# A change to a kernel

A Trainium2 kernel in raw Bass. Each change is traced through the code before it is run; then its result is given, and at the end why.

## The inputs

From the reference program:

~~~python
kernel_name = 'mk_decoder_postln_d1_seqx_r8_3f331e'
~~~

The reference program's inputs, by name, type and shape:

~~~text
x: float32 [4, 512, 128]
ctx_768: float32 [4, 77, 96]
L0_attn_w_x: float32 [128, 128]
L0_attn_b_x: float32 [128]
L0_attn_w_y: float32 [128, 128]
L0_attn_b_y: float32 [128]
L0_attn_conv_w: float32 [4, 128]
L0_attn_conv_b: float32 [128]
L0_attn_gi_w: float32 [128, 128]
L0_attn_gi_b: float32 [128]
L0_attn_ga_w: float32 [128, 128]
L0_attn_ga_b: float32 [128]
L0_attn_a_param: float32 [128]
L0_xattn_Wq: float32 [128, 128]
L0_xattn_bq: float32 [128]
L0_xattn_Wk: float32 [96, 128]
L0_xattn_bk: float32 [128]
L0_xattn_Wv: float32 [96, 128]
L0_xattn_bv: float32 [128]
L0_xattn_Wo: float32 [128, 128]
L0_xattn_bo: float32 [128]
L0_ffn_fc1_A: float32 [32, 128, 64]
L0_ffn_fc1_B: float32 [32, 64, 512]
L0_ffn_fc2_A: float32 [32, 512, 64]
L0_ffn_fc2_B: float32 [32, 64, 128]
L0_ffn_fc1_logits: float32 [32]
L0_ffn_fc2_logits: float32 [32]
~~~

## The kernel

This version passes the check below. Parts that the changes do not touch are left out, as marked.

~~~python
from contextlib import ExitStack
import numpy as np
import concourse.bass as bass
from concourse import mybir
ALU = mybir.AluOpType
ACT = mybir.ActivationFunctionType
F32 = mybir.dt.float32
F32R = mybir.dt.float32r
AX_X = mybir.AxisListType.X
P = 128
B, T, D = 4, 512, 128
TPB = T // P
NT = B * TPB
M, DC = 77, 96
H = 16
HD = D // H
HH = H // 2
HALF = HH * M
NG = H // 4
QUAD = 4 * M
RT = -(-HALF // P)
PADW = RT * P
VC = HD + 1
NP_, R, F = 32, 64, 512
KT = NP_ * R // P
FT = F // P
TW = 4
C_GATE = 8.0
CLAMP = 10000.0
SCALE = float(HD) ** -0.5
EPS = 1e-5
V_CW, V_BX, V_BY, V_CB, V_GIB, V_GAB, V_AP, V_BQ, V_BO, V_BQS = 0, 4, 5, 6, 7, 8, 9, 10, 11, 12
V_N = V_BQS + NG
W_X, W_Y, W_GI, W_GA, W_Q, W_O, W_QS = range(7)
W_N = W_QS + NG
def build(nc, xT, vecs, wpack, kvpack, logits, a1T, b1, a2T, b2, ident, hmask, vmask, out):
    with ExitStack() as ctx:
        def sb(name, shape, dt=F32):
            return ctx.enter_context(nc.sbuf_tensor(name, shape, dt))
        def sem(name):
            return ctx.enter_context(nc.semaphore(name))
# ... lines 42 to 49 left out
        x2n = aa[:].rearrange("p b (t d) -> p (b t) d", d=D)
        x2T = yy
# ... lines 52 to 54 left out
        idn = sb("idn", [P, P])
# ... lines 56 to 62 left out
        a1 = sb("a1", [P, KT, D])
# ... lines 64 to 66 left out
        w1 = sb("w1", [P, F])
        w2 = sb("w2", [P, FT, D])
# ... lines 69 to 78 left out
        oT = late[0:HH * VC, H * M + 4 * PADW:H * M + 4 * PADW + 2 * P]
        mx = sb("mx", [P, H])
        mc = sb("mc", [P, H])
        rden = sb("rden", [P, 2, H])
        st = sb("st", [P, 2, TPB, 6])
        mv = sb("mv", [P, 2, TPB, 2])
        ve = sb("ve", [P, 2, TPB])
        rs = sb("rs", [P, 2, TPB])
        nb = sb("nb", [P, 2, TPB])
        st3 = sb("st3", [P, TPB, 6])
        mv3 = sb("mv3", [P, TPB, 2])
        ve3 = sb("ve3", [P, TPB])
        rs3 = sb("rs3", [P, TPB])
        mhalf = sb("mhalf", [P, TPB])
        ot = a1[:, 0:2 * TPB].rearrange("p (s t) d -> p s t d", t=TPB)
        rr = a1[:, 2 * TPB:3 * TPB]
        on = a1[:, 3 * TPB:3 * TPB + 2]
        onT = a1[:, 3 * TPB + 2:4 * TPB]
        hT = b1s[:, 0:2 * FT].rearrange("p (s f) t -> p s f t", f=FT)
        ps = ctx.enter_context(nc.psum_tensor("ps", [P, 8, 512], F32))
        bank = [ps[:, i, :] for i in range(8)]
        flat = ps[:].rearrange("p a c -> p (a c)")
        SC = flat[:, 0:H * M]
        PT = flat[:, 3 * 512:3 * 512 + PADW]
        OB, MB, FB = bank[5], bank[6], bank[7]
        HC = HH * VC
        KPS = ps[:, 4:4 + NG - 1, :]
        AT, AN, TA = OB[0:HC, 0:2 * P], FB[:, 0:H * VC], FB[:, 256:256 + P]
        ld = {n: sem(f"ld_{n}") for n in ("vec", "x0", "x1", "x2", "x3", "w", "w2", "kv", "lg", "a1",
                                          "b1a", "b1b", "b2", "a2a", "a2b", "id", "hm", "vm")}
        s_const = sem("const_ready")
        s_abs = sem("abs_a_param")
        s_sp_e = sem("softplus_exp")
        s_sp_l = sem("softplus_ln")
        s_nsp = sem("neg_softplus_ready")
        s_lmax = sem("logit_max")
        s_lexp = sem("logit_exp")
        s_wsel = sem("primitive_weights")
# ... lines 117 to 163 left out
        s_pt = sem("turned_probs_ready")
        s_ot = sem("attention_channel_major")
        s_ots = sem("attention_in_sbuf")
        s_o = sem("attention_token_major")
        s_on = sem("attention_normed")
        s_ontps = sem("attention_turned")
        s_ont = sem("turned_attention_ready")
        s_rps = sem("r2_in_psum")
        s_var = sem("variance_ready")
        s_rstd = sem("rstd_ready")
        s_x2n = sem("ln2_ready")
        s_x2tps = sem("ln2_turned")
        s_x2t = sem("ln2_channel_major")
        s_hps = sem("hidden_in_psum")
        s_h = sem("hidden_ready")
        s_fps = sem("ffn_in_psum")
        s_r3 = sem("r3_ready")
        s_out = sem("output_ready")
        s_st = [sem(f"output_stored_{i}") for i in range(B)]
        s_var3 = sem("variance3_ready")
        s_rstd3 = sem("rstd3_ready")
        s_gin = sem("gated_input")
        s_pad = sem("probs_padding_zeroed")
        s_st2 = sem("ln2_statistics")
        s_dve = sem("vector_step")
        s_pool = sem("pool_step")
        block = ctx.enter_context(nc.Block())
        Q0_BANKS = (0, 1, 2, 6)
        Y_BANKS = (2, 3, 7, 1)
        @block.sync
        def _(sp):
            sp.dma_start(w[:, 0:2], wpack[:, 0:2]).then_inc(ld["w"], 16)
            sp.dma_start(xc[:, 0], xT[:, 0]).then_inc(ld["x0"], 16)
            sp.dma_start(vec[:], vecs).then_inc(ld["vec"], 16)
            sp.dma_start(lg[:], logits.partition_broadcast(P)).then_inc(ld["lg"], 16)
            for b in range(1, B):
                sp.dma_start(xc[:, b], xT[:, b]).then_inc(ld[f"x{b}"], 16)
            sp.dma_start(kvp[:], kvpack).then_inc(ld["kv"], 16)
            sp.dma_start(w[:, 2:], wpack[:, 2:]).then_inc(ld["w2"], 16)
            sp.dma_start(vm[:], vmask).then_inc(ld["vm"], 16)
            sp.dma_start(a1[:], a1T).then_inc(ld["a1"], 16)
            sp.dma_start(hm[:], hmask).then_inc(ld["hm"], 16)
            sp.dma_start(b1s[:, 0:KT // 2], b1[:, 0:KT // 2]).then_inc(ld["b1a"], 16)
            sp.dma_start(b2s[:], b2).then_inc(ld["b2"], 16)
            sp.dma_start(idn[:], ident).then_inc(ld["id"], 16)
            sp.dma_start(b1s[:, KT // 2:], b1[:, KT // 2:]).then_inc(ld["b1b"], 16)
            sp.dma_start(a2[:, 0:KT // 2], a2T[:, 0:KT // 2]).then_inc(ld["a2a"], 16)
            sp.dma_start(a2[:, KT // 2:], a2T[:, KT // 2:]).then_inc(ld["a2b"], 16)
            for b in range(1, B):
                sp.wait_ge(s_qh, b)
                sp.wait_ge(s_ql, b)
                if b >= 2:
                    sp.wait_ge(s_sps, TPB * (b - 1))
                for i, part in enumerate((qh, qh, ql, ql)):
                    for g in range(NG):
                        sp.dma_start(qs[32 * i:32 * i + 32, b % 2, g].bitcast(F32),
                                     part[32 * g:32 * g + 32, b].bitcast(F32)).then_inc(s_qs[b % 2], 16)
            for b in range(B):
                sp.wait_ge(s_out, b + 1)
                sp.dma_start(out[b].rearrange("(t p) d -> p t d", p=P), ot[:, b % 2]).then_inc(s_st[b], 16)
            for b in range(B):
                sp.wait_ge(s_st[b], 16)
        @block.tensor
        def _(pe):
            mm = nc.tensor.matmul
            def branch_x(b):
                pe.wait_ge(ld[f"x{b}"], 16)
                if b >= 2:
                    pe.wait_ge(s_x1, b - 1)
                mm(bank[b % 2], w[:, W_X], xc[:, b], start=True, stop=True).then_inc(s_x1ps, 1)
            def branch_y(b):
                if b == 3:
                    pe.wait_ge(s_x1, 4)
                mm(bank[Y_BANKS[b]], w[:, W_Y], xc[:, b], start=True, stop=True).then_inc(s_yps, 1)
            pe.wait_ge(ld["w"], 16)
            for b in range(2):
# ... lines 240 to 259 left out
            def gates(b):
                pe.wait_ge(s_x2, b + 1)
                if b == 0:
                    pe.wait_ge(ld["w2"], 16)
                    pe.wait_ge(s_x1, B)
                if b == 1:
                    pe.wait_ge(s_y, B)
                if b >= 2:
                    pe.wait_ge(s_gx, b - 1)
                mm(bank[b % 2], w[:, W_GI], x2[:, b], start=True, stop=True).then_inc(s_gxps, 1)
                if b == 0:
                    pe.wait_ge(s_y, 2)
                if b >= 2:
                    pe.wait_ge(s_ga, b - 1)
                mm(bank[2 + b % 2], w[:, W_GA], x2[:, b], start=True, stop=True).then_inc(s_gaps, 1)
            def values(b):
                if b == 0:
                    pe.wait_ge(s_kl, 1)
                if b >= 2:
                    pe.wait_ge(s_vhat, b - 1)
                for i in range(RT):
                    at = (i * P) % M
                    o = bank[5 + b % 2][:, i * D:(i + 1) * D] if i < RT - 1 else bank[4][:, b * D:(b + 1) * D]
                    last = mm(o, ctxr[:, b, at:at + P], wv, start=True, stop=True)
                last.then_inc(s_vps, 1)
            def compose_w1(lo, hi):
                for k in range(lo, hi):
                    if k == 0:
                        pe.wait_ge(s_a1w, 1)
                        pe.wait_ge(s_y, B)
                    if k % (KT // 2) == 0:
                        pe.wait_ge(ld["b1a" if k == 0 else "b1b"], 16)
                    last = mm(FB, a1[:, k], b1s[:, k], start=(k == 0), stop=(k == KT - 1))
                    if k == KT - 1:
                        last.then_inc(s_w1ps, 1)
            def compose_w2(lo, hi):
                for n in range(lo, hi):
                    j, k = divmod(n, KT)
                    if n == 0:
                        pe.wait_ge(s_w1, 1)
                        pe.wait_ge(s_b2w, 1)
                    if j == 0 and k % (KT // 2) == 0:
                        pe.wait_ge(ld["a2a" if k == 0 else "a2b"], 16)
                    last = mm(FB[:, j * D:(j + 1) * D], a2[:, k, j * P:(j + 1) * P], b2s[:, k],
                              start=(k == 0), stop=(k == KT - 1))
                    if n == FT * KT - 1:
                        last.then_inc(s_w2ps, 1)
# ... lines 307 to 319 left out
            def turn_ln1(b):
                pe.wait_ge(s_x1n, b + 1)
                if b == 0:
                    pe.wait_ge(s_vhat, B)
                if b >= 1:
                    pe.wait_ge(s_x1t, b)
                for i in range(TPB):
                    last = nc.tensor.transpose(OB[:, i * P:(i + 1) * P], x1n[:, b * TPB + i], idn[:])
                last.then_inc(s_x1tps, 1)
            def stack_q0():
                pe.wait_ge(s_x1t, 1)
                pe.wait_ge(s_gx, B)
                pe.wait_ge(s_ga, B)
                for g in range(NG):
                    mm(bank[Q0_BANKS[g]], w[:, W_QS + g], x2[:, 0], start=True, stop=True).then_inc(s_q0ps, 1)
            def project_q(b):
                pe.wait_ge(s_x1t, b + 1)
                if b == 1:
                    pe.wait_ge(s_q0l, NG)
                else:
                    pe.wait_ge(s_ql, b - 1)
                mm(MB, w[:, W_Q], x2[:, b], start=True, stop=True).then_inc(s_qps, 1)
            gates(0)
            gates(1)
# ... lines 344 to 358 left out
            def scores(t):
                b = t // TPB
                if t == 0:
                    pe.wait_ge(s_q0h, NG)
                    pe.wait_ge(s_q0l, NG)
                elif t % TPB == 0:
                    pe.wait_ge(s_qs[b % 2], 16 * 4 * NG * (2 if b == 3 else 1))
                if t % TPB == 0:
                    pe.wait_ge(s_ks, b + 1)
                if t >= 1:
                    pe.wait_ge(s_z, t)
                for g in range(NG):
                    lo = g * QUAD
                    while lo < (g + 1) * QUAD:
                        hi = min((g + 1) * QUAD, (lo // 512 + 1) * 512)
                        last = mm(SC[:, lo:hi], qs[:, b % 2, g, (t % TPB) * P:(t % TPB + 1) * P],
                                  ks[:, b, g, lo - g * QUAD:hi - g * QUAD], start=True, stop=True)
                        lo = hi
                last.then_inc(s_sps, 1)
            def turn_probs(t, f):
                n = 2 * t + f
                pe.wait_ge(s_p, n + 1)
                if n == 0:
                    pe.wait_ge(s_x1n, B)
                    pe.wait_ge(s_pad, 1)
                else:
                    pe.wait_ge(s_pt, n)
                for i in range(RT):
                    last = nc.tensor.transpose(PT[:, i * P:(i + 1) * P], pb[:, f, i * P:(i + 1) * P], idn[:])
                last.then_inc(s_ptps, 1)
            def weigh_values(t, f):
                pe.wait_ge(s_pt, 2 * t + f + 1)
                if t == 0 and f == 0:
                    pe.wait_ge(s_x1t, B)
                    pe.wait_ge(s_ones, 1)
                if t >= 1 and f == 0:
                    pe.wait_ge(s_ots, t)
                for i in range(RT):
                    last = mm(AT[:, f * P:(f + 1) * P], vhat[:, t // TPB, f, i].rearrange("p h c -> p (h c)"),
                              ptb[:, f, i * P:(i + 1) * P], start=(i == 0), stop=(i == RT - 1))
                last.then_inc(s_ot, 1)
            def turn_back(t):
                if t == 0:
                    pe.wait_ge(s_w2, 1)
                else:
                    pe.wait_ge(s_ont, t)
                pe.wait_ge(s_ots, t + 1)
                for f in range(2):
                    last = nc.tensor.transpose(AN[:, f * HC:(f + 1) * HC], oT[:, f * P:(f + 1) * P], idn[0:HC, 0:HC])
                last.then_inc(s_o, 1)
            def turn_attention(t):
                pe.wait_ge(s_on, t + 1)
                nc.tensor.transpose(TA, on[:, t % 2], idn[:]).then_inc(s_ontps, 1)
            def project(t):
                c = slice((t % TPB) * P, (t % TPB + 1) * P)
                pe.wait_ge(s_ont, t + 1)
                if t == 0:
                    pe.wait_ge(s_ql, B - 1)
                    pe.wait_ge(s_x1b, B)
                else:
                    pe.wait_ge(s_x2n, t)
                pe.wait_ge(s_ont, t + 1)
                mm(MB[:, 0:P], xc[:, t // TPB, c], idn[:], start=True, stop=False)
                mm(MB[:, 0:P], onT[:, t % 2], w[:, W_O], start=False, stop=True).then_inc(s_rps, 1)
            turn_r1(2)
            compose_w2(0, 8)
# ... lines 425 to 431 left out
            compose_w2(28, 34)
            project_q(2)
            scores(1)
            compose_w2(34, 46)
            turn_ln1(3)
            compose_w2(46, 54)
            project_q(3)
            turn_probs(0, 0)
            compose_w2(54, 64)
            for t in range(NT + 1):
                now, before = t < NT, t >= 1
                if t + 2 < NT:
                    scores(t + 2)
                if now:
                    turn_probs(t, 1)
                if before:
                    turn_attention(t - 1)
                if now:
                    weigh_values(t, 0)
                if before:
                    project(t - 1)
                if now:
                    weigh_values(t, 1)
                if t + 1 < NT:
                    turn_probs(t + 1, 0)
                if now:
                    turn_back(t)
            def ffn_turn(b):
                if b == 0:
                    pe.wait_ge(s_ont, NT)
                if b >= 1:
                    pe.wait_ge(s_x2t, b)
                pe.wait_ge(s_x2n, TPB * (b + 1))
                for i in range(TPB):
                    last = nc.tensor.transpose(FB[:, i * P:(i + 1) * P], x2n[:, b * TPB + i], idn[:])
                last.then_inc(s_x2tps, 1)
            def ffn_hidden(b, j):
                if j == 0:
                    pe.wait_ge(s_x2t, b + 1)
                if b == 0:
                    pe.wait_ge(s_pt, 2 * NT)
                    pe.wait_ge(s_z, NT)
                else:
                    pe.wait_ge(s_h, FT * (b - 1) + j + 1)
                mm(bank[j], w1[:, j * P:(j + 1) * P], x2T[:, b % 2], start=True, stop=True).then_inc(s_hps, 1)
            def ffn_out(b):
                o = bank[4 + b % 2]
                if b < 2:
                    pe.wait_ge(s_on, NT)
                    pe.wait_ge(s_ont, NT)
                else:
                    pe.wait_ge(s_r3, b - 1)
                pe.wait_ge(s_h, FT * (b + 1))
                for i in range(TPB):
                    for j in range(FT):
                        last = mm(o[:, i * P:(i + 1) * P], hT[:, b % 2, j, i * P:(i + 1) * P], w2[:, j],
                                  start=(j == 0), stop=(j == FT - 1))
                last.then_inc(s_fps, 1)
            ffn_turn(0)
            for j in range(FT):
                ffn_hidden(0, j)
            for b in range(B):
                if b + 1 < B:
                    ffn_turn(b + 1)
                    for j in range(FT):
                        ffn_hidden(b + 1, j)
                ffn_out(b)
        @block.scalar
        def _(act):
            def col(c):
                return vec[:, c:c + 1]
            fn = nc.scalar.activation
            act.wait_ge(s_abs, 1)
            fn(spt[:, 1:2], spt[:, 0:1], ACT.Exp, scale=-1.0).then_inc(s_sp_e, 1)
            act.wait_ge(s_lmax, 1)
            for i in range(2):
                last = fn(lg[:, i], lg[:, i], ACT.Exp, bias=lgm[:, i:i + 1], accum_out=lgs[:, i:i + 1])
            last.then_inc(s_lexp, 1)
            act.wait_ge(s_sp_e, 1)
            fn(spt[:, 2:3], spt[:, 1:2], ACT.Ln, bias=1.0).then_inc(s_sp_l, 1)
            act.wait_ge(s_const, 2)
            for b in range(B):
                act.wait_ge(s_x1ps, b + 1)
                fn(x1p[:, b, TW - 1:], bank[b % 2], ACT.Identity, bias=col(V_BX)).then_inc(s_x1, 1)
                act.wait_ge(s_x1, b + 1)
                fn(x2[:, b], x1p[:, b, 0:T], ACT.Identity, scale=col(V_CW), bias=col(V_CB)).then_inc(s_tap0, 1)
            for b in range(B):
                act.wait_ge(s_yps, b + 1)
                fn(yy[:, b], bank[Y_BANKS[b]], ACT.Gelu, bias=col(V_BY)).then_inc(s_y, 1)
            for b in range(B):
                act.wait_ge(s_gxps, b + 1)
                fn(gx[:, b], bank[b % 2], ACT.Sigmoid, bias=col(V_GIB)).then_inc(s_gx, 1)
                act.wait_ge(s_gaps, b + 1)
                fn(aa[:, b], bank[2 + b % 2], ACT.Sigmoid, bias=col(V_GAB)).then_inc(s_ga, 1)
            act.wait_ge(s_nsp, 1)
            def decay(b):
                act.wait_ge(s_u, b + 1)
                fn(aa[:, b], aa[:, b], ACT.Exp, scale=spt[:, 4:5]).then_inc(s_a, 1)
            for b in range(B):
                act.wait_ge(s_ga, b + 1)
                fn(uu[:, b], aa[:, b], ACT.Exp, scale=spt[:, 5:6]).then_inc(s_u, 1)
            decay(0)
            decay(1)
            for b in range(B):
                act.wait_ge(s_uc, b + 1)
                fn(uu[:, b], uu[:, b], ACT.Sqrt, scale=-1.0, bias=1.0).then_inc(s_mult, 1)
            decay(2)
            decay(3)
            def take_w1():
                act.wait_ge(s_w1ps, 1)
                nc.scalar.copy(w1[:], FB).then_inc(s_w1, 1)
            def take_w2():
                act.wait_ge(s_w2ps, 1)
                nc.scalar.copy(w2[:].rearrange("p j d -> p (j d)"), FB).then_inc(s_w2, 1)
            def ln1(b):
                act.wait_ge(s_rstd, b + 1)
                for i in range(TPB):
                    last = fn(x1n[:, b * TPB + i], bank[3 + b % 2][:, i * P:(i + 1) * P], ACT.Identity,
                              scale=rs[:, b % 2, i:i + 1], bias=nb[:, b % 2, i:i + 1])
                last.then_inc(s_x1n, 1)
            def take_ln1(b):
                act.wait_ge(s_x1tps, b + 1)
                nc.scalar.copy(x2[:, b], OB).then_inc(s_x1t, 1)
            def take_q0():
                for g in range(NG):
                    act.wait_ge(s_q0ps, g + 1)
                    fn(qs[:, 0, g], bank[Q0_BANKS[g]], ACT.Identity,
                       bias=col(V_BQS + g)).then_inc(s_q0h, 1)
            def take_q(b):
                act.wait_ge(s_qps, b)
                act.wait_ge(s_hy, b + 1)
                fn(qh[:, b], MB, ACT.Identity, bias=col(V_BQ)).then_inc(s_qh, 1)
            def cap(t):
                act.wait_ge(s_z, t + 1)
                z = zb[t % 2][:, HALF:2 * HALF]
                fn(z, z, ACT.Relu, scale=-1.0).then_inc(s_zn, 1)
            def probs(t, f):
                n = 2 * t + f
                act.wait_ge(s_zn if f else s_zc, t + 1)
                if n >= 2:
                    act.wait_ge(s_ptps, n - 1)
                fn(pb[:, f, 0:HALF], zb[t % 2][:, f * HALF:(f + 1) * HALF], ACT.Exp,
                   scale=-1.0 if f else 1.0).then_inc(s_p, 1)
            def take_probs(t, f):
                n = 2 * t + f
                act.wait_ge(s_ptps, n + 1)
                if n >= 2:
                    act.wait_ge(s_ot, n - 1)
                nc.scalar.copy(ptb[:, f], PT).then_inc(s_pt, 1)
            def take_attention(t):
                act.wait_ge(s_ontps, t + 1)
                nc.scalar.copy(onT[:, t % 2], TA).then_inc(s_ont, 1)
            def take_out(t):
                act.wait_ge(s_ot, 2 * (t + 1))
                if t >= 1:
                    act.wait_ge(s_o, t)
                nc.scalar.copy(oT, AT).then_inc(s_ots, 1)
            def ln2(t):
                act.wait_ge(s_rstd, B + t + 1)
                fn(x2n[:, t], MB[:, 0:P], ACT.Identity, scale=rs[:, t % 2, 0:1],
                   bias=nb[:, t % 2, 0:1]).then_inc(s_x2n, 1)
            ln1(0)
            take_ln1(0)
            take_w1()
            take_q0()
            for b in range(1, 3):
                ln1(b)
# ... lines 599 to 601 left out
            probs(0, 0)
            ln1(3)
            take_ln1(3)
            probs(0, 1)
            take_q(3)
            take_probs(0, 0)
            cap(1)
            probs(1, 0)
            take_w2()
            for t in range(NT + 2):
                now = t < NT
                if now:
                    take_probs(t, 1)
                if 1 <= t <= NT:
                    take_attention(t - 1)
                if t >= 2:
                    ln2(t - 2)
                if t + 1 < NT:
                    probs(t + 1, 1)
                if now:
                    take_out(t)
                if t + 1 < NT:
                    take_probs(t + 1, 0)
                if t + 2 < NT:
                    cap(t + 2)
                    probs(t + 2, 0)
            for b in range(B):
                act.wait_ge(s_x2tps, b + 1)
                if b >= 2:
                    act.wait_ge(s_hps, FT * (b - 1))
                nc.scalar.copy(x2T[:, b % 2], FB).then_inc(s_x2t, 1)
                if b >= 2:
                    act.wait_ge(s_fps, b - 1)
                for j in range(FT):
                    act.wait_ge(s_hps, FT * b + j + 1)
                    fn(hT[:, b % 2, j], bank[j], ACT.Gelu_apprx_tanh).then_inc(s_h, 1)
        @block.vector
        def _(dve):
            steps = [0]
            def step(ins):
                steps[0] += 1
                ins.then_inc(s_dve, 1)
                dve.wait_ge(s_dve, steps[0])
            v = nc.vector
            v.memset(mhalf[:], -0.5).then_inc(s_const, 1)
            dve.wait_ge(ld["vec"], 16)
            step(v.tensor_scalar(spt[:, 6:7], vec[:, V_AP:V_AP + 1], -1.0, None, ALU.mult))
            v.tensor_tensor(spt[:, 0:1], spt[:, 6:7], vec[:, V_AP:V_AP + 1], ALU.max).then_inc(s_abs, 1)
            dve.wait_ge(ld["lg"], 16)
            step(v.tensor_reduce(lgm[:], lg[:], AX_X, ALU.max))
            v.tensor_scalar(lgm[:], lgm[:], -1.0, None, ALU.mult).then_inc(s_lmax, 1)
            dve.wait_ge(s_lexp, 1)
            step(v.reciprocal(lgs[:], lgs[:]))
# ... lines 655 to 663 left out
            step(v.tensor_scalar(spt[:, 4:5], spt[:, 3:4], -C_GATE, None, ALU.mult))
            v.tensor_scalar(spt[:, 5:6], spt[:, 3:4], -2.0 * C_GATE, None, ALU.mult).then_inc(s_nsp, 1)
            def v_heads(b):
                dve.wait_ge(s_vps, b + 1)
                for f in range(2):
                    last = v.tensor_tensor(
                        vhat[:, b, f, 0:RT - 1, :, 0:HD],
                        bank[5 + b % 2].rearrange("p (i f h c) -> p f i h c", i=RT - 1, f=2, h=HH)[:, f],
                        vm[:, 0:RT - 1].unsqueeze(3).to_broadcast([P, RT - 1, HH, HD]), ALU.mult)
                last.then_inc(s_vhat, 1)
            def v_heads_last():
                for f in range(2):
                    last = v.tensor_tensor(
                        vhat[:, :, f, RT - 1, :, 0:HD],
                        bank[4].rearrange("p (b f h c) -> p f b h c", b=B, f=2, h=HH)[:, f],
                        vm[:, RT - 1].unsqueeze(1).unsqueeze(3).to_broadcast([P, B, HH, HD]), ALU.mult)
                last.then_inc(s_vhat, 1)
            for b in range(B):
                dve.wait_ge(s_tap0, b + 1)
                for i in range(1, TW):
                    ins = v.scalar_tensor_tensor(x2[:, b], x1p[:, b, i:i + T], vec[:, V_CW + i:V_CW + i + 1],
                                                 x2[:, b], ALU.mult, ALU.add)
                    if i < TW - 1:
                        step(ins)
                ins.then_inc(s_x2, 1)
            dve.wait_ge(s_kps, 1)
            def of_k(q):
                return ((KPS[q, :, 0:B * M], kst[q, 0:NG - 1]),
                        (KPS[q, 0:2, B * M:B * M + 2 * M],
                         kst[q, NG - 1].rearrange("p (i m) -> p i m", i=2)))
            for src, dst in of_k(slice(0, P)):
                ins = v.tensor_scalar(dst, src, SCALE, None, ALU.mult)
            ins.then_inc(s_kh, 1)
            dve.wait_ge(s_kh, 1)
            for i in (1, 3):
                for src, dst in of_k(slice(32 * i, 32 * i + 32)):
                    ins = v.scalar_tensor_tensor(dst, src, SCALE, dst.bitcast(F32), ALU.mult, ALU.subtract)
            ins.then_inc(s_kl, 1)
            def cap_u(b):
                dve.wait_ge(s_u, b + 1)
                v.tensor_scalar(uu[:, b], uu[:, b], 1.0, None, ALU.min).then_inc(s_uc, 1)
# ... lines 705 to 714 left out
            def recur(b):
                dve.wait_ge(s_mult, b + 1)
                dve.wait_ge(s_gin, b + 1)
                step(v.tensor_tensor(gx[:, b, 1:], gx[:, b, 1:], uu[:, b, 1:], ALU.mult))
                dve.wait_ge(s_a, b + 1)
                step(v.tensor_tensor_scan(uu[:, b], aa[:, b], gx[:, b], 0.0, ALU.mult, ALU.add))
                dve.wait_ge(s_y, b + 1)
                v.tensor_tensor(yy[:, b], yy[:, b], uu[:, b], ALU.mult).then_inc(s_hy, 1)
            def stats(src, slot, n):
                for i in range(n):
                    ins = v.bn_stats(st[:, slot, i], src(i))
                step(ins)
                for i in range(n):
                    ins = v.bn_aggr(mv[:, slot, i], st[:, slot, i])
                ins.then_inc(s_var, 1)
            def ln1_stats(b):
                dve.wait_ge(s_r1ps, b + 1)
                if b >= 2:
                    dve.wait_ge(s_x1n, b - 1)
                stats(lambda i: bank[3 + b % 2][:, i * P:(i + 1) * P], b % 2, TPB)
            def q0_low():
                hi = slice(P // 2, P)
                for g in range(NG):
                    dve.wait_ge(s_q0h, g + 1)
                    v.scalar_tensor_tensor(qs[hi, 0, g], bank[Q0_BANKS[g]][hi], vec[hi, V_BQS + g:V_BQS + g + 1],
                                           qs[hi, 0, g].bitcast(F32), ALU.add, ALU.subtract).then_inc(s_q0l, 1)
            def q_low(b):
                dve.wait_ge(s_qh, b)
                v.scalar_tensor_tensor(ql[:, b], MB, vec[:, V_BQ:V_BQ + 1], qh[:, b].bitcast(F32), ALU.add,
                                       ALU.subtract).then_inc(s_ql, 1)
            def top_score(t):
                dve.wait_ge(s_sps, t + 1)
                step(v.tensor_reduce(mx[:], SC.rearrange("p (h m) -> p h m", m=M), AX_X, ALU.max))
                step(v.tensor_scalar(mc[:], mx[:], CLAMP, -CLAMP, ALU.min, ALU.max))
            def shift_scores(t):
                if t >= 2:
                    dve.wait_ge(s_p, 2 * (t - 1))
                v.scalar_tensor_tensor(zb[t % 2].rearrange("p (h m) -> p h m", m=M),
                                       SC.rearrange("p (h m) -> p h m", m=M), -CLAMP,
                                       mc[:].unsqueeze(2).to_broadcast([P, H, M]),
                                       ALU.max, ALU.subtract).then_inc(s_z, 1)
                dve.wait_ge(s_z, t + 1)
                v.tensor_scalar(zb[t % 2][:, 0:HALF], zb[t % 2][:, 0:HALF], 0.0, None, ALU.min).then_inc(s_zc, 1)
            def norm_heads(t):
                dve.wait_ge(s_o, t + 1)
                if t >= 2:
                    dve.wait_ge(s_ontps, t - 1)
                o = AN.rearrange("p (h c) -> p h c", c=VC)
                step(v.reciprocal(rden[:, t % 2], o[:, :, HD]))
                v.tensor_tensor(on[:, t % 2].rearrange("p (h c) -> p h c", c=HD), o[:, :, 0:HD],
                                rden[:, t % 2].unsqueeze(2).to_broadcast([P, H, HD]), ALU.mult).then_inc(s_on, 1)
            def ln2_stats(t):
                dve.wait_ge(s_rps, t + 1)
                if t < 2:
                    dve.wait_ge(s_x1n, B)
                v.bn_stats(st[:, t % 2, 0], MB[:, 0:P]).then_inc(s_st2, 1)
            def ln2_mean(t):
                dve.wait_ge(s_st2, t + 1)
                if t >= 2:
                    dve.wait_ge(s_rstd, B + t - 1)
                v.bn_aggr(mv[:, t % 2, 0], st[:, t % 2, 0]).then_inc(s_var, 1)
            recur(0)
            recur(1)
# ... lines 778 to 790 left out
            q_low(3)
            for t in range(NT + 1):
                if t + 2 < NT:
                    top_score(t + 2)
                    shift_scores(t + 2)
                if t >= 1:
                    ln2_stats(t - 1)
                    ln2_mean(t - 1)
                if t < NT:
                    norm_heads(t)
            for b in range(B):
                dve.wait_ge(s_fps, b + 1)
                if b >= 1:
                    dve.wait_ge(s_out, b)
                v.tensor_tensor(rr.rearrange("p t d -> p (t d)"), bank[4 + b % 2],
                                x2n[:, b * TPB:(b + 1) * TPB].rearrange("p t d -> p (t d)"),
                                ALU.add).then_inc(s_r3, 1)
                dve.wait_ge(s_r3, b + 1)
                for i in range(TPB):
                    ins = v.bn_stats(st3[:, i], rr[:, i])
                step(ins)
                for i in range(TPB):
                    ins = v.bn_aggr(mv3[:, i], st3[:, i])
                ins.then_inc(s_var3, 1)
                dve.wait_ge(s_rstd3, b + 1)
                if b >= 2:
                    dve.wait_ge(s_st[b - 2], 16)
                for i in range(TPB):
                    ins = v.tensor_scalar(ot[:, b % 2, i], rr[:, i], mv3[:, i, 0:1], rs3[:, i:i + 1],
                                          ALU.subtract, ALU.mult)
                ins.then_inc(s_out, 1)
        @block.gpsimd
        def _(pool):
            g = nc.gpsimd
            g.memset(x1p[:, :, 0:TW - 1], 0.0).then_inc(s_const, 1)
            pool.wait_ge(ld["vm"], 16)
            g.tensor_copy(vhat[:].rearrange("p b f i h c -> p (b f) (i h) c")[:, :, :, HD],
                          vm[:].rearrange("p i h -> p (i h)").unsqueeze(1).to_broadcast([P, 2 * B, RT * HH])
                          ).then_inc(s_ones, 1)
            pool.wait_ge(s_wsel, 1)
            pool.wait_ge(ld["a1"], 16)
            g.tensor_tensor(a1[:], a1[:], wsel[:, 0, :].unsqueeze(2).to_broadcast([P, KT, D]),
                            ALU.mult).then_inc(s_a1w, 1)
            pool.wait_ge(ld["b2"], 16)
            g.tensor_tensor(b2s[:], b2s[:], wsel[:, 1, :].unsqueeze(2).to_broadcast([P, KT, D]),
                            ALU.mult).then_inc(s_b2w, 1)
            def gate_input(b):
                pool.wait_ge(s_gx, b + 1)
                g.tensor_tensor(gx[:, b], gx[:, b], x2[:, b], ALU.mult).then_inc(s_gin, 1)
            def add_x(b):
                pool.wait_ge(s_hy, b + 1)
                g.tensor_tensor(xc[:, b], xc[:, b], yy[:, b], ALU.add).then_inc(s_r1, 1)
            def add_bo(b):
                pool.wait_ge(s_x1t, b + 1)
                g.tensor_tensor(xc[:, b], x2[:, b], vec[:, V_BO:V_BO + 1].to_broadcast([P, T]),
                                ALU.add).then_inc(s_x1b, 1)
            def part_heads(b):
                if b == 0:
                    pool.wait_ge(s_kl, 1)
                    pool.wait_ge(ld["hm"], 16)
                for gr in range(NG):
                    last = g.tensor_tensor(ks[:, b, gr].rearrange("p (h m) -> p h m", m=M),
                                           kst[:, gr, b * M:(b + 1) * M].bitcast(F32).unsqueeze(1).to_broadcast([P, 4, M]),
                                           hm[:].unsqueeze(2).to_broadcast([P, 4, M]), ALU.mult)
                last.then_inc(s_ks, 1)
            steps = [0]
            def step(ins):
                steps[0] += 1
                ins.then_inc(s_pool, 1)
                pool.wait_ge(s_pool, steps[0])
            def root(n, slot, width):
                pool.wait_ge(s_var, n + 1)
                step(g.tensor_scalar(ve[:, slot, 0:width], mv[:, slot, 0:width, 1], EPS, 1.0, ALU.add, ALU.mult))
                step(g.tensor_tensor(rs[:, slot, 0:width], ve[:, slot, 0:width], mhalf[:, 0:width], ALU.pow))
                step(g.tensor_tensor(ve[:, slot, 0:width], mv[:, slot, 0:width, 0], rs[:, slot, 0:width], ALU.mult))
                g.tensor_scalar(nb[:, slot, 0:width], ve[:, slot, 0:width], 0.0, -1.0, ALU.add,
                                ALU.mult).then_inc(s_rstd, 1)
            def root3(b):
                pool.wait_ge(s_var3, b + 1)
                step(g.tensor_scalar(ve3[:], mv3[:, :, 1], EPS, 1.0, ALU.add, ALU.mult))
                g.tensor_tensor(rs3[:], ve3[:], mhalf[:], ALU.pow).then_inc(s_rstd3, 1)
            for b in range(B):
                gate_input(b)
            part_heads(0)
            pool.wait_ge(s_const, 2)
            add_x(0)
            add_x(1)
            root(0, 0, TPB)
            add_x(2)
            root(1, 1, TPB)
            add_x(3)
            root(2, 0, TPB)
            root(3, 1, TPB)
            pool.wait_ge(s_w1ps, 1)
            g.memset(pb[:, :, HALF:PADW], 0.0).then_inc(s_pad, 1)
            part_heads(1)
            for b in range(B):
                add_bo(b)
            part_heads(2)
            part_heads(3)
            for t in range(NT):
                root(B + t, t % 2, 1)
            for b in range(B):
                root3(b)
def kernel(x, ctx_768, L0_attn_w_x, L0_attn_b_x, L0_attn_w_y, L0_attn_b_y, L0_attn_conv_w, L0_attn_conv_b,
           L0_attn_gi_w, L0_attn_gi_b, L0_attn_ga_w, L0_attn_ga_b, L0_attn_a_param, L0_xattn_Wq, L0_xattn_bq,
           L0_xattn_Wk, L0_xattn_bk, L0_xattn_Wv, L0_xattn_bv, L0_xattn_Wo, L0_xattn_bo, L0_ffn_fc1_A,
           L0_ffn_fc1_B, L0_ffn_fc2_A, L0_ffn_fc2_B, L0_ffn_fc1_logits, L0_ffn_fc2_logits):
    import concourse.bacc as bacc
    from concourse.bass_utils import run_bass_kernel_spmd
    c = np.ascontiguousarray
    a = {}
    a["xT"] = c(np.transpose(x, (2, 0, 1)))
    a["vecs"] = c(np.stack([*L0_attn_conv_w, L0_attn_b_x, L0_attn_b_y, L0_attn_conv_b, L0_attn_gi_b,
                            L0_attn_ga_b, L0_attn_a_param, L0_xattn_bq, L0_xattn_bo,
                            *np.tile(L0_xattn_bq.reshape(NG, D // NG), (1, 4))], axis=1))
    a["wpack"] = c(np.stack([L0_attn_w_x, L0_attn_w_y, L0_attn_gi_w, L0_attn_ga_w, L0_xattn_Wq, L0_xattn_Wo,
                             *(np.tile(L0_xattn_Wq[:, i:i + 32], (1, 4)) for i in range(0, D, 32))], axis=1))
    ctxT = np.transpose(ctx_768, (2, 0, 1))
    ctxT = np.concatenate([ctxT, ctxT, ctxT], axis=2).reshape(DC, B * 3 * M)
    ctxT = np.concatenate([ctxT, np.ones((1, B * 3 * M), np.float32)], axis=0)
    wk = np.concatenate([L0_xattn_Wk, L0_xattn_bk[None]], axis=0)
    wkv = np.concatenate([*(np.tile(wk[:, i:i + 32], (1, 4)) for i in range(0, D, 32)),
                          np.concatenate([L0_xattn_Wv, L0_xattn_bv[None]], axis=0)], axis=1)
    a["kvpack"] = c(np.concatenate([ctxT, wkv], axis=1))
    a["logits"] = c(np.stack([L0_ffn_fc1_logits, L0_ffn_fc2_logits]))
    a["a1T"] = c(np.transpose(np.transpose(L0_ffn_fc1_A, (0, 2, 1)).reshape(KT, P, D), (1, 0, 2)))
    a["b1"] = c(np.transpose(L0_ffn_fc1_B.reshape(KT, P, F), (1, 0, 2)))
    a["a2T"] = c(np.transpose(np.transpose(L0_ffn_fc2_A, (0, 2, 1)).reshape(KT, P, F), (1, 0, 2)))
    a["b2"] = c(np.transpose(L0_ffn_fc2_B.reshape(KT, P, D), (1, 0, 2)))
    a["ident"] = np.eye(P, dtype=np.float32)
    a["hmask"] = c(np.tile(np.repeat(np.eye(4, dtype=np.float32), HD, axis=0), (4, 1)))
    row = np.arange(PADW)
    a["vmask"] = c(np.transpose((row[:, None] // M == np.arange(HH)[None]).astype(np.float32).reshape(RT, P, HH),
                                (1, 0, 2)))
    nc = bacc.Bacc("TRN2", target_bir_lowering=False, num_devices=1)
    names = ["xT", "vecs", "wpack", "kvpack", "logits", "a1T", "b1", "a2T", "b2", "ident", "hmask", "vmask"]
    arrays = {f"in_{n}": a[n] for n in names}
    args = [nc.dram_tensor(f"in_{n}", a[n].shape, F32, kind="ExternalInput").ap() for n in names]
    out = nc.dram_tensor("out", (B, T, D), F32, kind="ExternalOutput").ap()
    build(nc, *args, out)
    r = run_bass_kernel_spmd(nc, [arrays], core_ids=[0])
    return r.results[0]["out"]
~~~

## The check

Each version is built for the chip and then run in the instruction-level simulator with its race detector on. The run must end, and the outputs must be finite and agree with the reference within bounds. A version can fail by a data race, a semaphore race, a deadlock, NaN or inf, wrong values, a read of memory that it has not written, or a refusal by the build. The simulator fills memory that was never written with NaN and refuses most reads of bytes that still belong to an earlier tile.

## Change 1, to the kernel above

~~~diff
--- before.py
+++ after.py
@@ -24,6 +24,9 @@
 NP_, R, F = 32, 64, 512
 KT = NP_ * R // P
 FT = F // P
+UT = TPB // 2
+NU = NT // UT
+OT_N = 4
 TW = 4
 C_GATE = 8.0
 CLAMP = 10000.0
@@ -85,13 +88,13 @@
         ve = sb("ve", [P, 2, TPB])
         rs = sb("rs", [P, 2, TPB])
         nb = sb("nb", [P, 2, TPB])
-        st3 = sb("st3", [P, TPB, 6])
-        mv3 = sb("mv3", [P, TPB, 2])
-        ve3 = sb("ve3", [P, TPB])
-        rs3 = sb("rs3", [P, TPB])
+        st3 = sb("st3", [P, 2, UT, 6])
+        mv3 = sb("mv3", [P, 2, UT, 2])
+        ve3 = sb("ve3", [P, 2, UT])
+        rs3 = sb("rs3", [P, 2, UT])
         mhalf = sb("mhalf", [P, TPB])
-        ot = a1[:, 0:2 * TPB].rearrange("p (s t) d -> p s t d", t=TPB)
-        rr = a1[:, 2 * TPB:3 * TPB]
+        ot = a1[:, 0:OT_N * UT].rearrange("p (s t) d -> p s t d", t=UT)
+        rr = a1[:, OT_N * UT:(OT_N + 2) * UT].rearrange("p (s t) d -> p s t d", t=UT)
         on = a1[:, 3 * TPB:3 * TPB + 2]
         onT = a1[:, 3 * TPB + 2:4 * TPB]
         hT = b1s[:, 0:2 * FT].rearrange("p (s f) t -> p s f t", f=FT)
@@ -104,6 +107,7 @@
         HC = HH * VC
         KPS = ps[:, 4:4 + NG - 1, :]
         AT, AN, TA = OB[0:HC, 0:2 * P], FB[:, 0:H * VC], FB[:, 256:256 + P]
+        TX = FB[:, 256 + P:]
         ld = {n: sem(f"ld_{n}") for n in ("vec", "x0", "x1", "x2", "x3", "w", "w2", "kv", "lg", "a1",
                                           "b1a", "b1b", "b2", "a2a", "a2b", "id", "hm", "vm")}
         s_const = sem("const_ready")
@@ -179,7 +183,7 @@
         s_fps = sem("ffn_in_psum")
         s_r3 = sem("r3_ready")
         s_out = sem("output_ready")
-        s_st = [sem(f"output_stored_{i}") for i in range(B)]
+        s_st = [sem(f"output_stored_{i}") for i in range(OT_N)]
         s_var3 = sem("variance3_ready")
         s_rstd3 = sem("rstd3_ready")
         s_gin = sem("gated_input")
@@ -218,11 +222,13 @@
                     for g in range(NG):
                         sp.dma_start(qs[32 * i:32 * i + 32, b % 2, g].bitcast(F32),
                                      part[32 * g:32 * g + 32, b].bitcast(F32)).then_inc(s_qs[b % 2], 16)
-            for b in range(B):
-                sp.wait_ge(s_out, b + 1)
-                sp.dma_start(out[b].rearrange("(t p) d -> p t d", p=P), ot[:, b % 2]).then_inc(s_st[b], 16)
-            for b in range(B):
-                sp.wait_ge(s_st[b], 16)
+            for u in range(NU):
+                b, i = divmod(u * UT, TPB)
+                sp.wait_ge(s_out, u + 1)
+                sp.dma_start(out[b, i * P:(i + UT) * P].rearrange("(t p) d -> p t d", p=P),
+                             ot[:, u % OT_N]).then_inc(s_st[u % OT_N], 16)
+            for i in range(OT_N):
+                sp.wait_ge(s_st[i], 16 * (NU // OT_N))
         @block.tensor
         def _(pe):
             mm = nc.tensor.matmul
@@ -402,6 +408,8 @@
                     pe.wait_ge(s_w2, 1)
                 else:
                     pe.wait_ge(s_ont, t)
+                if t >= 3:
+                    pe.wait_ge(s_x2t, t - 2)
                 pe.wait_ge(s_ots, t + 1)
                 for f in range(2):
                     last = nc.tensor.transpose(AN[:, f * HC:(f + 1) * HC], oT[:, f * P:(f + 1) * P], idn[0:HC, 0:HC])
@@ -409,6 +417,11 @@
             def turn_attention(t):
                 pe.wait_ge(s_on, t + 1)
                 nc.tensor.transpose(TA, on[:, t % 2], idn[:]).then_inc(s_ontps, 1)
+            def turn_ln2(t):
+                pe.wait_ge(s_x2n, t + 1)
+                if t >= 1:
+                    pe.wait_ge(s_x2t, t)
+                nc.tensor.transpose(TX, x2n[:, t], idn[:]).then_inc(s_x2tps, 1)
             def project(t):
                 c = slice((t % TPB) * P, (t % TPB + 1) * P)
                 pe.wait_ge(s_ont, t + 1)
@@ -438,7 +451,7 @@
             project_q(3)
             turn_probs(0, 0)
             compose_w2(54, 64)
-            for t in range(NT + 1):
+            for t in range(NT):
                 now, before = t < NT, t >= 1
                 if t + 2 < NT:
                     scores(t + 2)
@@ -446,56 +459,60 @@
                     turn_probs(t, 1)
                 if before:
                     turn_attention(t - 1)
+                if t >= 3:
+                    turn_ln2(t - 3)
                 if now:
                     weigh_values(t, 0)
+                if now:
+                    weigh_values(t, 1)
                 if before:
                     project(t - 1)
-                if now:
-                    weigh_values(t, 1)
                 if t + 1 < NT:
                     turn_probs(t + 1, 0)
                 if now:
                     turn_back(t)
-            def ffn_turn(b):
-                if b == 0:
-                    pe.wait_ge(s_ont, NT)
-                if b >= 1:
-                    pe.wait_ge(s_x2t, b)
-                pe.wait_ge(s_x2n, TPB * (b + 1))
-                for i in range(TPB):
-                    last = nc.tensor.transpose(FB[:, i * P:(i + 1) * P], x2n[:, b * TPB + i], idn[:])
-                last.then_inc(s_x2tps, 1)
             def ffn_hidden(b, j):
-                if j == 0:
-                    pe.wait_ge(s_x2t, b + 1)
+                pe.wait_ge(s_x2t, TPB * (b + 1))
                 if b == 0:
                     pe.wait_ge(s_pt, 2 * NT)
                     pe.wait_ge(s_z, NT)
                 else:
                     pe.wait_ge(s_h, FT * (b - 1) + j + 1)
-                mm(bank[j], w1[:, j * P:(j + 1) * P], x2T[:, b % 2], start=True, stop=True).then_inc(s_hps, 1)
-            def ffn_out(b):
-                o = bank[4 + b % 2]
-                if b < 2:
-                    pe.wait_ge(s_on, NT)
-                    pe.wait_ge(s_ont, NT)
+                mm(bank[j], w1[:, j * P:(j + 1) * P], x2T[:, b], start=True, stop=True).then_inc(s_hps, 1)
+            def ffn_out(u):
+                b, first = divmod(u * UT, TPB)
+                if u == 0:
+                    pe.wait_ge(s_pt, 2 * NT)
+                elif u == 1:
+                    pe.wait_ge(s_ots, NT)
+                elif u == 2:
+                    pe.wait_ge(s_x2n, NT)
+                elif u == 3:
+                    pe.wait_ge(s_x2t, NT)
                 else:
-                    pe.wait_ge(s_r3, b - 1)
+                    pe.wait_ge(s_r3, u - 3)
                 pe.wait_ge(s_h, FT * (b + 1))
-                for i in range(TPB):
+                for i in range(UT):
                     for j in range(FT):
-                        last = mm(o[:, i * P:(i + 1) * P], hT[:, b % 2, j, i * P:(i + 1) * P], w2[:, j],
+                        last = mm(bank[4 + u % 4][:, i * P:(i + 1) * P],
+                                  hT[:, b % 2, j, (first + i) * P:(first + i + 1) * P], w2[:, j],
                                   start=(j == 0), stop=(j == FT - 1))
                 last.then_inc(s_fps, 1)
-            ffn_turn(0)
-            for j in range(FT):
-                ffn_hidden(0, j)
-            for b in range(B):
-                if b + 1 < B:
-                    ffn_turn(b + 1)
+            turn_attention(NT - 1)
+            turn_ln2(NT - 3)
+            ffn_hidden(0, 0)
+            project(NT - 1)
+            ffn_hidden(0, 1)
+            turn_ln2(NT - 2)
+            ffn_hidden(0, 2)
+            ffn_hidden(0, 3)
+            turn_ln2(NT - 1)
+            for b in range(1, B + 1):
+                if b < B:
                     for j in range(FT):
-                        ffn_hidden(b + 1, j)
-                ffn_out(b)
+                        ffn_hidden(b, j)
+                for u in range(NU // B * (b - 1), NU // B * b):
+                    ffn_out(u)
         @block.scalar
         def _(act):
             def col(c):
@@ -580,12 +597,17 @@
                 nc.scalar.copy(ptb[:, f], PT).then_inc(s_pt, 1)
             def take_attention(t):
                 act.wait_ge(s_ontps, t + 1)
+                if t >= 2:
+                    act.wait_ge(s_x2tps, t - 1)
                 nc.scalar.copy(onT[:, t % 2], TA).then_inc(s_ont, 1)
             def take_out(t):
                 act.wait_ge(s_ot, 2 * (t + 1))
                 if t >= 1:
                     act.wait_ge(s_o, t)
                 nc.scalar.copy(oT, AT).then_inc(s_ots, 1)
+            def take_ln2(t):
+                act.wait_ge(s_x2tps, t + 1)
+                nc.scalar.copy(x2T[:, t // TPB, (t % TPB) * P:(t % TPB + 1) * P], TX).then_inc(s_x2t, 1)
             def ln2(t):
                 act.wait_ge(s_rstd, B + t + 1)
                 fn(x2n[:, t], MB[:, 0:P], ACT.Identity, scale=rs[:, t % 2, 0:1],
@@ -608,12 +630,14 @@
             cap(1)
             probs(1, 0)
             take_w2()
-            for t in range(NT + 2):
+            for t in range(NT):
                 now = t < NT
                 if now:
                     take_probs(t, 1)
-                if 1 <= t <= NT:
+                if t >= 1:
                     take_attention(t - 1)
+                if t >= 3:
+                    take_ln2(t - 3)
                 if t >= 2:
                     ln2(t - 2)
                 if t + 1 < NT:
@@ -625,16 +649,24 @@
                 if t + 2 < NT:
                     cap(t + 2)
                     probs(t + 2, 0)
-            for b in range(B):
-                act.wait_ge(s_x2tps, b + 1)
+            def hidden(b, j):
+                act.wait_ge(s_hps, FT * b + j + 1)
                 if b >= 2:
-                    act.wait_ge(s_hps, FT * (b - 1))
-                nc.scalar.copy(x2T[:, b % 2], FB).then_inc(s_x2t, 1)
-                if b >= 2:
-                    act.wait_ge(s_fps, b - 1)
+                    act.wait_ge(s_fps, NU // B * (b - 1))
+                fn(hT[:, b % 2, j], bank[j], ACT.Gelu_apprx_tanh).then_inc(s_h, 1)
+            take_attention(NT - 1)
+            take_ln2(NT - 3)
+            ln2(NT - 2)
+            hidden(0, 0)
+            hidden(0, 1)
+            take_ln2(NT - 2)
+            ln2(NT - 1)
+            hidden(0, 2)
+            hidden(0, 3)
+            take_ln2(NT - 1)
+            for b in range(1, B):
                 for j in range(FT):
-                    act.wait_ge(s_hps, FT * b + j + 1)
-                    fn(hT[:, b % 2, j], bank[j], ACT.Gelu_apprx_tanh).then_inc(s_h, 1)
+                    hidden(b, j)
         @block.vector
         def _(dve):
             steps = [0]
@@ -798,27 +830,35 @@
                     ln2_mean(t - 1)
                 if t < NT:
                     norm_heads(t)
-            for b in range(B):
-                dve.wait_ge(s_fps, b + 1)
-                if b >= 1:
-                    dve.wait_ge(s_out, b)
-                v.tensor_tensor(rr.rearrange("p t d -> p (t d)"), bank[4 + b % 2],
-                                x2n[:, b * TPB:(b + 1) * TPB].rearrange("p t d -> p (t d)"),
+            def add_ffn(u):
+                dve.wait_ge(s_fps, u + 1)
+                if u >= 2:
+                    dve.wait_ge(s_out, u - 1)
+                v.tensor_tensor(rr[:, u % 2].rearrange("p t d -> p (t d)"), bank[4 + u % 4][:, 0:UT * P],
+                                x2n[:, u * UT:(u + 1) * UT].rearrange("p t d -> p (t d)"),
                                 ALU.add).then_inc(s_r3, 1)
-                dve.wait_ge(s_r3, b + 1)
-                for i in range(TPB):
-                    ins = v.bn_stats(st3[:, i], rr[:, i])
+            def ln3_stats(u):
+                dve.wait_ge(s_r3, u + 1)
+                for i in range(UT):
+                    ins = v.bn_stats(st3[:, u % 2, i], rr[:, u % 2, i])
                 step(ins)
-                for i in range(TPB):
-                    ins = v.bn_aggr(mv3[:, i], st3[:, i])
+                for i in range(UT):
+                    ins = v.bn_aggr(mv3[:, u % 2, i], st3[:, u % 2, i])
                 ins.then_inc(s_var3, 1)
-                dve.wait_ge(s_rstd3, b + 1)
-                if b >= 2:
-                    dve.wait_ge(s_st[b - 2], 16)
-                for i in range(TPB):
-                    ins = v.tensor_scalar(ot[:, b % 2, i], rr[:, i], mv3[:, i, 0:1], rs3[:, i:i + 1],
-                                          ALU.subtract, ALU.mult)
+            def ln3(u):
+                dve.wait_ge(s_rstd3, u + 1)
+                if u >= OT_N:
+                    dve.wait_ge(s_st[u % OT_N], 16 * (u // OT_N))
+                for i in range(UT):
+                    ins = v.tensor_scalar(ot[:, u % OT_N, i], rr[:, u % 2, i], mv3[:, u % 2, i, 0:1],
+                                          rs3[:, u % 2, i:i + 1], ALU.subtract, ALU.mult)
                 ins.then_inc(s_out, 1)
+            for u in range(NU + 1):
+                if u < NU:
+                    add_ffn(u)
+                    ln3_stats(u)
+                if u >= 1:
+                    ln3(u - 1)
         @block.gpsimd
         def _(pool):
             g = nc.gpsimd
@@ -865,10 +905,10 @@
                 step(g.tensor_tensor(ve[:, slot, 0:width], mv[:, slot, 0:width, 0], rs[:, slot, 0:width], ALU.mult))
                 g.tensor_scalar(nb[:, slot, 0:width], ve[:, slot, 0:width], 0.0, -1.0, ALU.add,
                                 ALU.mult).then_inc(s_rstd, 1)
-            def root3(b):
-                pool.wait_ge(s_var3, b + 1)
-                step(g.tensor_scalar(ve3[:], mv3[:, :, 1], EPS, 1.0, ALU.add, ALU.mult))
-                g.tensor_tensor(rs3[:], ve3[:], mhalf[:], ALU.pow).then_inc(s_rstd3, 1)
+            def root3(u):
+                pool.wait_ge(s_var3, u + 1)
+                step(g.tensor_scalar(ve3[:, u % 2], mv3[:, u % 2, :, 1], EPS, 1.0, ALU.add, ALU.mult))
+                g.tensor_tensor(rs3[:, u % 2], ve3[:, u % 2], mhalf[:, 0:UT], ALU.pow).then_inc(s_rstd3, 1)
             for b in range(B):
                 gate_input(b)
             part_heads(0)
@@ -890,8 +930,8 @@
             part_heads(3)
             for t in range(NT):
                 root(B + t, t % 2, 1)
-            for b in range(B):
-                root3(b)
+            for u in range(NU):
+                root3(u)
 def kernel(x, ctx_768, L0_attn_w_x, L0_attn_b_x, L0_attn_w_y, L0_attn_b_y, L0_attn_conv_w, L0_attn_conv_b,
            L0_attn_gi_w, L0_attn_gi_b, L0_attn_ga_w, L0_attn_ga_b, L0_attn_a_param, L0_xattn_Wq, L0_xattn_bq,
            L0_xattn_Wk, L0_xattn_bk, L0_xattn_Wv, L0_xattn_bv, L0_xattn_Wo, L0_xattn_bo, L0_ffn_fc1_A,
~~~

### Trace

1. Hunks in order.
 - Constants: UT=2, NU=8, since NT = 4·4 = 16, and OT_N=4.
 - st3/mv3/ve3/rs3 get two slots of UT. `ot` is a1 rows 0..7 (4 slots × 2), `rr` is a1 rows 8..11 (2 slots × 2). `on` stays rows 12..13 and `onT` rows 14..15.
 - `TX = FB[:, 384:512]`, bank 7. s_st has 4 semaphores. SP stores 8 units.
 - PE: turn_back waits s_x2t; new turn_ln2; loop shortened to NT; project moved after weigh_values(t,1); ffn_hidden and ffn_out rewritten; tail unrolled.
 - ACT: take_attention waits s_x2tps; take_ln2; tail `hidden`. DVE: add_ffn, ln3_stats, ln3. Pool: root3 per unit.

2. Shapes. x2T = yy, indexed `x2T[:, t // TPB, 0:512 piece]`, so yy holds B batches of T columns; `yy[:, b]` with b up to 3 already appears. TX is [P,128], and the transpose in is x2n[:, t] [128,128]. AN is FB[:, 0:144], TA is 256:384, TX 384:512: disjoint columns, all bank 7. `out[b, i*P:(i+UT)*P]` is 256 rows rearranged to p 2 d, matching ot[:, slot]. `mhalf[:, 0:UT]` matches ve3[:, slot].

3. Is yy free when take_ln2(0) writes it? Its readers are `add_x(b)` on Pool and the recurrence on DVE. x2n(0) needs s_rstd ≥ 5, incremented by Pool's root(4), which waits s_var fed after all earlier work. add_x(3) ends with s_r1, which turn_r1 (left out) consumes; printed ln1/turn_ln1 chains run through it. The base also wrote all of yy after x1n existed. x2n aliases aa: unchanged writer ln2.

4. Bank 7 conflicts in the main loop. Users: PE turn_back(AN), turn_attention(TA), turn_ln2(TX); readers DVE norm_heads(AN), ACT take_attention(TA), take_ln2(TX). Every PE write must miss every reader of the bank.
 - turn_attention(t-1) waits s_on ≥ t, so norm_heads(t-1) is done. Is take_ln2(t-4) done? turn_back(t-1), earlier on PE, waited s_x2t ≥ t-3, which is take_ln2(t-4). For t=4 that is turn_back(3) waiting s_x2t ≥ 1: yes. take_attention(t-2): turn_back(t-1) waited s_ont ≥ t-1: yes.
 - turn_ln2(t-3) in trip t comes straight after turn_attention(t-1). It waits s_x2n ≥ t-2 and s_x2t ≥ t-3. Can ACT's take_attention(t-1) be reading TA while this transpose writes TX? take_attention(t-1) starts at s_ontps ≥ t, while PE could be writing TX: a PE write and an ACT read in one bank. That gate is `act.wait_ge(s_x2tps, t - 1)` inside take_attention(t'), t'=t-1: it waits s_x2tps ≥ t-2, i.e. turn_ln2(t-3) complete. Closed for t' ≥ 2. For t'=1 (trip 2), no turn_ln2 runs. DVE reading AN: norm_heads(t-1) done; norm_heads(t) needs turn_back(t), later.
 - turn_back(t) writes AN: waits s_ont ≥ t and s_x2t ≥ t-2, so take_attention(t-1) and take_ln2(t-3) are finished.
 - norm_heads(t) reads AN versus PE's next write: turn_attention(t) waits s_on. DVE and ACT both reading bank 7: norm_heads(t) follows turn_back(t), which followed both ACT reads; the next ACT read follows s_on. Ordered.

5. Does the new take_attention wait make a cycle? In trip t, ACT take_attention(t-1) needs turn_ln2(t-3), needing s_x2n ≥ t-2, i.e. ln2(t-3). ACT ran ln2(t-3) in trip t-1. It also needs s_x2t ≥ t-3, take_ln2(t-4), in trip t-1. Good. take_ln2(t-3) follows at once.

6. Order of project and weigh_values(t,1). Project(t-1) waits s_ont ≥ t and s_x2n ≥ t-1. ACT ln2(t-2) in trip t supplies the latter after take_attention(t-1); it needs rstd from project(t-2), trip t-1. weigh_values(t,1) waits s_pt ≥ 2t+2, supplied by take_probs(t,1), ACT's first action in the trip. ACT take_probs(t,1) waits s_ptps ≥ 2t+2 from PE turn_probs(t,1), which needs probs(t,1) in the previous ACT trip. take_out(t) needs s_ot from both weigh_values, already issued. take_probs(t+1,0) needs turn_probs(t+1,0), which waits s_pt 2t+2: fine. DVE ln2_stats(t-1) waits project(t-1) before norm_heads(t), which is after turn_back(t): PE order matches. DVE top_score(t+2) waits scores(t+2), which opens PE's trip and waits s_z ≥ t+2, from the previous DVE trip.

7. weigh_values(t,0) waits s_ots ≥ t, bank 5 read by take_out(t-1). take_out(t) waits both. No new writer of bank 5 in the loop. Does weigh_values(t,0) overlap take_out(t-1)? No. PT bank: 3*512 + 5*128 = 2176, so banks 3 and 4; HALF=616, RT=5, confirms. SC is 1232 columns, banks 0,1,2.

8. onT slot and aliasing: take_attention(t) overwrites onT[t%2] last read by project(t-2). s_ontps ≥ t+1 means turn_attention(t) done; on PE, project(t-2) ran in trip t-1, before turn_attention(t) in trip t+1. MATMULs complete in program order. on slot reuse: norm_heads(t) waits s_ontps ≥ t-1. Good.

9. Tail PE: turn_attention(15) needs s_on 16; turn_back(15) waited s_x2t ≥ 13, so take_ln2(12) is done. turn_ln2(13): needs s_x2n ≥ 14, s_x2t ≥ 13. ACT trip 15 ran ln2(13) and take_ln2(12). ACT tail take_attention(15) waits s_x2tps ≥ 14: turn_ln2(13). Good. ffn_hidden(0,0) waits s_x2t ≥ 4, s_pt 32, s_z 16; bank 0 last read by shift_scores(15): covered by s_z. hidden banks 0..3: bank 3 (PT) read by take_probs, s_pt 32.
 project(15) waits s_ont 16, s_x2n ≥ 15: ACT ln2(14) precedes hidden(0,0) and needs only project(14), in PE trip 15. Good. ffn_hidden(0,1). turn_ln2(14): s_x2n 15, s_x2t ≥ 14 (take_ln2(13), before ln2(14)). Bank 7 then: take_attention(15) precedes take_ln2(13) on ACT, FIFO; s_x2t 14 needs that ACT copy completed, and project(15) waited s_ont 16. ACT hidden(0,0), (0,1) need PE's first two; take_ln2(14) needs turn_ln2(14); ln2(15) needs project(15). turn_ln2(15): s_x2n 16, s_x2t 15; ACT supplies both before hidden(0,2), and ffn_hidden(0,2),(0,3) are already issued. No cycle.

10. ffn_out banks 4..7. u=0 bank 4: PT, s_pt 32. u=1 bank 5: s_ots 16. u=2 bank 6 (MB): s_x2n 16; the DVE bn_stats read precedes rstd. u=3 bank 7: s_x2t 16, and AN's last reader norm_heads(15) gave s_on 16. u≥4: s_r3 ≥ u-3, i.e. add_ffn(u-4): matches. Issue: ffn_out(0) follows ffn_hidden(1,*), which waits s_h ≥ j+1 and s_x2t ≥ 8.

11. hT slot: hidden(b≥2) waits s_fps ≥ 2(b-1), i.e. units 0..2b-3, batch b-2's included. Good. Cycle for b=2: PE ffn_hidden(2) precedes ffn_out(2,3), and ffn_out(0,1) come earlier. Good. hT aliases b1s rows 0..7; compose_w1 finished long before. x2T needs no reuse.

12. a1 aliasing: with `rr` rows 8..11 and `ot` rows 0..7, compose_w1 is done before. rr slot: add_ffn(u) waits s_out ≥ u-1, i.e. ln3(u-2). st3/mv3 slot: ln3_stats(u) writes mv3[u%2]; ln3(u-2) completed via s_out, and root3(u-2) via s_rstd3. st3 reader bn_aggr(u-2) gave s_var3, observed through rstd3. rs3 slot: root3(u) waits s_var3 u+1, after s_out u-1. ve3: root3(u) rewrites the slot whose `pow` reader fed s_rstd3(u-2), seen by DVE before var3(u).
 Does one `step` on the last of two bn_stats order the first? VectorE is strict FIFO, and its writes precede the waited last. s_var3 on the last bn_aggr similarly.

13. Store semaphores: s_st[u%4] gets 16 at u and u+4. ln3(4) waits s_st[0] ≥ 16; the second DMA on it issues after s_out 5, following that wait. SP final wait 32 each. No two in-flight DMAs share one.

14. Semaphores against multi-increment doubt: s_h from ACT, s_x2tps from PE alone, s_x2t ACT alone. s_rstd reuse unchanged. ln2(t) writes x2n while mv/st slots keep their waits. Does st slot guard hold? ln2_stats(t) writes st[t%2] after ln2_mean(t-2), which incremented s_var; ln2_mean(t-1), t≥3, waited s_rstd ≥ B+t-2, i.e. root of t-2, and so is past it. rs slot: root(B+t) rewrites rs[t%2] read by ln2(t-2); project(t) waited s_x2n ≥ t, covering it.

15. s_x2n wait in project: MB bank 6 rewritten after ln2(t-1) read, and the bn_stats read before it. Remaining uncertainty: left-out declarations (yy's shape, late) and turn_r1. The riskiest new access is TX sharing bank 7 with TA and AN; `act.wait_ge(s_x2tps, t - 1)` and `pe.wait_ge(s_x2t, t - 2)` close both directions. The forecast is a pass.

Verdict before the run: it passes the check (chance of passing: 86 in 100).

### Result

The version passed the check.

## Why change 1 passed

A near version failed with a data race:

~~~text
PsumBankConflict: PSUM bank conflict (core 0): Activation READ(ps) and the earlier PE WRITE(ps) both use PSUM bank 7, partitions 0-31, and nothing orders them: the earlier instruction is PE instruction #280 and engine Activation is only synchronized with PE instructions through #279.
Prior Instruction I-539 :  PE Matmult wait:S[ln2_ready]>=1 out=[dt.float32@ps_set+3968:[[4096, 128], [1, 128]]] in=[dt.float32@idn_set:[[128, 128], [1, 128]], dt.float32@aa_set:[[2048, 128], [1, 128]]] start_tensor_calc=True stop_tensor_calc=True is_transpose=True tile_size=(128, 128) tile_position=(0, 0)  update:S[ln2_turned]++1
[cut]
~~~

From that version to this one:

~~~diff
--- before.py
+++ after.py
@@ -598,4 +598,6 @@
             def take_attention(t):
                 act.wait_ge(s_ontps, t + 1)
+                if t >= 2:
+                    act.wait_ge(s_x2tps, t - 1)
                 nc.scalar.copy(onT[:, t % 2], TA).then_inc(s_ont, 1)
             def take_out(t):
~~~

The new transpose target `TX = FB[:, 256 + P:]` shares PSUM bank 7 with `TA` and `AN`. The weakest place is PE trip t: `turn_attention(t - 1)` is followed at once by `turn_ln2(t - 3)`. The first raises `s_ontps`, which lets ACT read `TA` while PE may still be writing `TX`. The columns are disjoint, but the Trainium skill's PSUM page states that two engines on one bank and 32-partition quadrant at once collide, whatever the address. The message applies that rule.

The line that holds is `act.wait_ge(s_x2tps, t - 1)` in `take_attention`. The near version lacks exactly that wait. Its message names a PE transpose out of `aa_set` (the memory of `x2n`), waiting `ln2_ready` >= 1 and writing at offset 3968 = 7·512 + 384. That is `turn_ln2(0)` writing `TX`. ACT was synchronized only through #279, one short of #280. The ACT reader is likely `take_attention(2)`; its text is cut. With the wait, `take_attention(2)` needs `s_x2tps` at 1, which `turn_ln2(0)` gives.

In the reverse direction, `pe.wait_ge(s_x2t, t - 2)` in `turn_back` makes the next `AN` write follow the `TX` read. The wait on `s_ots` at t + 1 implies the same, since ACT runs `take_out(t)` after `take_ln2(t - 3)`. A version without that line was not run.

The trace in hindsight. The forecast was right. Step 4 decided it, finding the PE-write, ACT-read pair in bank 7 and the closing wait.

Step 3 is false: "The base also wrote all of yy". The base wrote `x2T[:, b % 2]`, batches 0 and 1 only.

Step 14 is false: s_rstd ≥ B+t-2 is "root of t-2". That count shows the root of t-3; what orders the `st` reuse is `project(t)`, which waited `s_x2n` ≥ t.

Step 3 leans on the left-out `turn_r1`. Step 12's reading that one `step` on the last `bn_stats` covers the first is an inference. The simulator pass settles both doubts for the checker; on a chip, not run.

To carry over. When a new PSUM tile is placed in unused columns of a bank already shared by two engines, check every reader of that bank against the new write, including a reader released by the instruction just before it on the same PE queue.
